# A change to a kernel

A Trainium2 kernel in Tile for eight cores. Each change is traced through the code before it is run; then its result is given, and at the end why.

## The inputs

From the reference program:

~~~python
kernel_name = 'mk_seq_postln_d1_jaxref_r4_a0f94d'
_drawn_inputs = setup_float32
def setup_float32(seed: int=0):
    np.random.seed(seed)
    _w = jnp.asarray
    def _L0_attn_setup():
        import math
        import jax, jax.numpy as jnp
        import numpy as np
        D = 256
        NH = 16
        DH = D // NH
        def _rope(q, k, base=10000.0):
            half = q.shape[-1] // 2
            freqs = jnp.arange(half, dtype=q.dtype) / half
            theta = 1.0 / base ** freqs
            t = jnp.arange(q.shape[-2], dtype=q.dtype)
            ang = t[:, None] * theta[None, :]
            cos = jnp.cos(ang)[None, None, :, :]
            sin = jnp.sin(ang)[None, None, :, :]
            def rot(x):
                x1, x2 = (x[..., :half], x[..., half:])
                return jnp.concatenate([x1 * cos - x2 * sin, x1 * sin + x2 * cos], axis=-1)
            return (rot(q), rot(k))
        key = jax.random.key(0)
        k1, k2, k3 = jax.random.split(key, 3)
        x = jax.random.normal(k1, (2, 512, D), dtype=jnp.float32)
        s = 1.0 / math.sqrt(D)
        W_qkv = jax.random.normal(k2, (D, 3 * D), dtype=jnp.float32) * s
        W_o = jax.random.normal(k3, (D, D), dtype=jnp.float32) * s
        return {'x': x, 'W_qkv': W_qkv, 'W_o': W_o}
    _L0_attn_in = _L0_attn_setup()
    def _L0_ffn_setup():
        import jax, jax.numpy as jnp
        import numpy as np
        IN_DIM = 256
        OUT_DIM = 256
        NUM_EXPERTS = 8
        TOP_K = 2
        key = jax.random.key(0)
        ks = jax.random.split(key, 5)
        s = 1.0 / np.sqrt(IN_DIM)
        x = jax.random.normal(ks[0], (4, 512, IN_DIM), dtype=jnp.float32)
        Wg = jax.random.uniform(ks[1], (IN_DIM, NUM_EXPERTS), jnp.float32, -s, s)
        bg = jnp.zeros((NUM_EXPERTS,), jnp.float32)
        We = jax.random.uniform(ks[2], (NUM_EXPERTS, OUT_DIM, IN_DIM), jnp.float32, -s, s)
        be = jax.random.uniform(ks[3], (NUM_EXPERTS, OUT_DIM), jnp.float32, -s, s)
        return {'x': x, 'Wg': Wg, 'bg': bg, 'We': We, 'be': be}
    _L0_ffn_in = _L0_ffn_setup()
    _d = {'L0_attn_x': _L0_attn_in['x'], 'L0_attn_W_qkv': _L0_attn_in['W_qkv'], 'L0_attn_W_o': _L0_attn_in['W_o'], 'L0_ffn_Wg': _L0_ffn_in['Wg'], 'L0_ffn_bg': _L0_ffn_in['bg'], 'L0_ffn_We': _L0_ffn_in['We'], 'L0_ffn_be': _L0_ffn_in['be']}
    _x0 = _d['L0_attn_x']
    _d['L0_attn_x'] = jax.random.normal(jax.random.fold_in(jax.random.key(0), 1), (16, 1024, 256), dtype=_x0.dtype)
    del _x0
    return _d
def setup_float32(seed=0):
    import zlib
    import numpy as np
    out = dict(_drawn_inputs(seed))
    spreads = {'L0_ffn_bg': (0.0, 0.1)}
    factors = {}
    for name, (base, spread) in spreads.items():
        noise = np.random.default_rng([zlib.crc32(name.encode()), seed]).standard_normal(out[name].shape)
        drawn = base * np.exp(spread * noise) if base else spread * noise
        out[name] = jnp.asarray(drawn.astype(out[name].dtype))
    for name, factor in factors.items():
        out[name] = (out[name] * factor).astype(out[name].dtype)
    return out
def setup_inputs():
    return {k: jnp.asarray(v).astype(jnp.bfloat16) for k, v in setup_float32(0).items()}
~~~

## The kernel

This version passes the check below.

~~~python
import numpy as np
import ml_dtypes
import concourse.bass as bass
import concourse.tile as tile
from concourse import mybir
from concourse.mybir import ActivationFunctionType as AF
from concourse.mybir import AluOpType as ALU
BF = mybir.dt.bfloat16
F32 = mybir.dt.float32
NB, T, D, NH, NE = 2, 1024, 256, 16, 8
NT = T // 128
PE = mybir.EngineType.PE
def input_shard_spec():
    return {"L0_attn_x": (("core_a", "core_b", "hbm"), None, None)}
def _const_table():
    p = np.arange(128)
    d = p % 16
    theta = 1.0 / (10000.0 ** ((d % 8) / 8.0))
    ang = np.arange(T)[None, :] * theta[:, None]
    cos = np.cos(ang)
    sin = np.where(d < 8, -1.0, 1.0)[:, None] * np.sin(ang)
    ident = np.eye(128)
    ix = np.zeros((128, 2, 264))
    ix[:, 0, 0:128] = ident
    ix[:, 1, 128:256] = ident
    small = np.concatenate([ident, ix.reshape(128, -1)], axis=1)
    even = ((p // 16) % 2 == 0).astype(np.float64)
    msk = np.stack([even, 1.0 - even], axis=1)
    return (
        np.concatenate([small, msk], axis=1).astype(ml_dtypes.bfloat16),
        np.concatenate([cos, sin], axis=1).astype(ml_dtypes.bfloat16),
    )
def kernel(tc, ins, outs):
    nc = tc.nc
    x_in, wqkv_in, wo_in = ins["L0_attn_x"], ins["L0_attn_W_qkv"], ins["L0_attn_W_o"]
    wg_in, bg_in, we_in, be_in = ins["L0_ffn_Wg"], ins["L0_ffn_bg"], ins["L0_ffn_We"], ins["L0_ffn_be"]
    out = outs[0]
    small_np, cs_np = _const_table()
    small_d = nc.inline_tensor(small_np, name="small_consts")
    cs_d = nc.inline_tensor(cs_np, name="rope_consts")
    PSUM = bass.MemoryType.PSUM
    with (
        tc.tile_pool(name="const", bufs=1) as cp,
        tc.tile_pool(name="work", bufs=3) as wp,
        tc.tile_pool(name="probs", bufs=20) as pp,
        tc.tile_pool(name="ps_s", bufs=3, space=PSUM) as ps_s,
        tc.tile_pool(name="ps_m", bufs=2, space=PSUM) as ps_m,
    ):
        xs = [cp.tile([128, NT, D], BF, name=f"x{b}") for b in range(NB)]
        wq = cp.tile([128, 2, 768], BF, name="wqkv")
        wsw = cp.tile([128, 2, 512], BF, name="wsw")
        sm = cp.tile([128, 128 + 528 + 2], BF, name="sm")
        cs = cp.tile([128, 2, T], BF, name="cs")
        wox = cp.tile([128, 2, 264], BF, name="wox")
        wg = cp.tile([128, 2, NE], BF, name="wg")
        be = cp.tile([NE, D], BF, name="be")
        bgr = cp.tile([1, NE], BF, name="bgr")
        we_nat = cp.tile([128, NE, 2, D], BF, name="we_nat")
        weT = cp.tile([128, 2, NE, D], BF, name="weT")
        xv = [x_in[b].rearrange("(t p) d -> p t d", p=128) for b in range(NB)]
        nc.sync.dma_start(out=xs[0][:, 0:2, :], in_=xv[0][:, 0:2, :])
        nc.scalar.dma_start(out=wq[:], in_=wqkv_in[:, :].rearrange("(k p) o -> p k o", p=128))
        nc.sync.dma_start(out=sm[:], in_=small_d[:, :])
        nc.scalar.dma_start(out=cs[:], in_=cs_d[:, :].rearrange("p (c t) -> p c t", c=2))
        nc.sync.dma_start(out=xs[0][:, 2:4, :], in_=xv[0][:, 2:4, :])
        nc.sync.dma_start(out=xs[0][:, 4:8, :], in_=xv[0][:, 4:8, :])
        nc.sync.dma_start(out=wox[:, :, 0:256], in_=wo_in[:, :].rearrange("(k p) o -> p k o", p=128))
        nc.sync.dma_start(out=wg[:], in_=wg_in[:, :].rearrange("(k p) e -> p k e", p=128))
        nc.sync.dma_start(out=be[:], in_=be_in[:, :])
        nc.sync.dma_start(out=bgr[:], in_=bg_in[:].unsqueeze(0))
        nc.sync.dma_start(out=xs[1][:], in_=xv[1])
        nc.sync.dma_start(out=we_nat[:], in_=we_in[:, :, :].rearrange("e (c p) i -> p e c i", p=128))
        ident = sm[:, 0:128]
        ix = sm[:, 128:656].rearrange("p (k o) -> p k o", k=2)
        mskb = sm[:, 656:658]
        msk = cp.tile([128, 2], F32, name="msk")
        neg1 = cp.tile([128, 128], BF, name="neg1")
        warm = cp.tile([128, 1], F32, name="warm")
        eps = cp.tile([128, 1], F32, name="eps")
        mhalf = cp.tile([128, 1], F32, name="mhalf")
        gs = cp.tile([128, 2, NE], F32, name="gs")
        nc.gpsimd.memset(neg1[:], -1.0)
        nc.gpsimd.memset(eps[:], 1e-5)
        nc.gpsimd.memset(mhalf[:], -0.5)
        nc.vector.memset(warm[:], 0.0)
        nc.scalar.activation(warm[:], warm[:], AF.Exp)
        nc.vector.tensor_copy(msk[:], mskb)
        xT = [cp.tile([128, 2, T], BF, name=f"xT{b}") for b in range(NB)]
        qT = [cp.tile([128, 2, T], BF, name=f"qT{b}") for b in range(NB)]
        kM = [[cp.tile([128, 2, T], BF, name=f"k{m}{b}") for m in range(2)] for b in range(NB)]
        va = [cp.tile([128, NT, NH, 17], BF, name=f"va{b}") for b in range(NB)]
        for b in range(NB):
            nc.gpsimd.memset(va[b][:, :, :, 16:17], 1.0)
        rden = cp.tile([128, NB * NT, NH], F32, name="rden")
        obuf = cp.tile([128, NB * NT, D], BF, name="obuf")
        every = cp.tile([128, 8, NB * NT, D], BF, name="every")
        wv = wq[:, :, 0:512].rearrange("p k (h s d) -> p k h s d", s=2, d=8)
        sv = wsw[:].rearrange("p k (h s d) -> p k h s d", s=2, d=8)
        for k in range(2):
            nc.vector.tensor_copy(sv[:, k, :, 0, :], wv[:, k, :, 1, :])
            nc.vector.tensor_copy(sv[:, k, :, 1, :], wv[:, k, :, 0, :])
        nc.vector.tensor_copy(ix[:, :, 256:264], wg[:])
        def mtile(shape, dtype, name):
            return ps_m.tile(shape, dtype, tag="m", name=name)
        def rstd(dst, mv):
            nc.vector.tensor_scalar(out=dst[:], in0=mv[:, 1:2], scalar1=1e-5, scalar2=None, op0=ALU.add)
            nc.gpsimd.tensor_tensor(out=dst[:], in0=dst[:], in1=mhalf[:], op=ALU.pow)
        def qkv(b, c, early=False):
            sl = slice(c * 256, (c + 1) * 256)
            tp = mtile([128, 2, 256], BF, "tp")
            for i in range(2):
                for k in range(2):
                    nc.tensor.transpose(tp[:, k, i * 128 : (i + 1) * 128], xs[b][:, 2 * c + i, k * 128 : (k + 1) * 128], ident)
            if early:
                nc.scalar.copy(xT[b][:, :, sl], tp[:])
            else:
                nc.vector.tensor_copy(xT[b][:, :, sl], tp[:])
            yield 300, True
            for g in range(2):
                for s in range(2):
                    ps = mtile([128, 2, 256], F32, "ab")
                    col = s * 256 + g * 128
                    for v, w in ((0, wq), (1, wsw)):
                        for k in range(2):
                            nc.tensor.matmul(ps[:, v, :], lhsT=w[:, k, col : col + 128], rhs=xT[b][:, k, sl], start=k == 0, stop=k == 1)
                    tt = wp.tile([128, 2, 256], BF, tag="rt", name="rt", bufs=3)
                    nc.vector.tensor_tensor(out=tt[:], in0=ps[:], in1=cs[:, :, sl], op=ALU.mult)
                    if s == 0:
                        nc.vector.tensor_tensor(out=qT[b][:, g, sl], in0=tt[:, 0, :], in1=tt[:, 1, :], op=ALU.add)
                    else:
                        kr = wp.tile([128, 256], BF, tag="kr", name="kr", bufs=3)
                        nc.vector.tensor_tensor(out=kr[:], in0=tt[:, 0, :], in1=tt[:, 1, :], op=ALU.add)
                        for m in range(2):
                            nc.vector.tensor_scalar(out=kM[b][m][:, g, sl], in0=kr[:], scalar1=msk[:, m : m + 1], scalar2=None, op0=ALU.mult)
                    yield 520, False
            ps = mtile([128, 2, 256], F32, "vp")
            for i in range(2):
                t = 2 * c + i
                for k in range(2):
                    nc.tensor.matmul(ps[:, i, :], lhsT=xT[b][:, k, t * 128 : (t + 1) * 128], rhs=wq[:, k, 512:768], start=k == 0, stop=k == 1)
            nc.vector.tensor_copy(va[b][:, 2 * c : 2 * c + 2, :, 0:16], ps[:].rearrange("p i (h d) -> p i h d", d=16))
            yield 520, False
        def prep():
            for e in range(NE):
                tp = mtile([128, 2, 256], BF, "wt")
                for oc in range(2):
                    for k in range(2):
                        nc.tensor.transpose(tp[:, k, oc * 128 : (oc + 1) * 128], we_nat[:, e, oc, k * 128 : (k + 1) * 128], ident)
                nc.vector.tensor_copy(weT[:, :, e, :], tp[:])
                yield 300, False
        def prep_gate():
            woT = wp.tile([128, 2, 256], BF, name="woT", bufs=1)
            tp = mtile([128, 2, 256], BF, "wt")
            for oc in range(2):
                for k in range(2):
                    nc.tensor.transpose(tp[:, oc, k * 128 : (k + 1) * 128], wox[:, k, oc * 128 : (oc + 1) * 128], ident)
            nc.vector.tensor_copy(woT[:], tp[:])
            yield 300, True
            ps = mtile([128, 2, 2, NE], F32, "gp")
            for k in range(2):
                for oc in range(2):
                    nc.tensor.matmul(ps[:, 0, k, :], lhsT=woT[:, oc, k * 128 : (k + 1) * 128], rhs=wg[:, oc, :], start=oc == 0, stop=oc == 1)
            nc.vector.tensor_copy(wox[:, :, 256:264], ps[:, 0])
            yield 100, True
            ps = mtile([128, 2, NE], F32, "gp2")
            for k in range(2):
                nc.tensor.matmul(ps[:, 0, :], lhsT=neg1[:], rhs=wg[:, k, :], start=k == 0, stop=k == 1)
            nc.tensor.matmul(ps[:, 1, :], lhsT=neg1[0:1, :], rhs=bgr[0:1, :], start=True, stop=True)
            nc.vector.tensor_copy(gs[:], ps[:])
            yield 100, True
        def pv_work(b, t, P):
            pv = mtile([128, NH, 17], F32, "pv")
            for hi, h in enumerate([0, 1, 2, 3, 8, 9, 10, 11, 4, 5, 6, 7, 12, 13, 14, 15]):
                g, j, par = h // 8, (h % 8) // 2, h % 2
                for kb in range(t + 1):
                    nc.tensor.matmul(pv[:, h, :], lhsT=P[kb][j // 2][:, j % 2, g * 2 + par, :], rhs=va[b][:, kb, h, :], start=kb == 0, stop=kb == t)
                if hi < NH - 1:
                    yield 27 * (t + 1), False
            bt = b * NT + t
            nc.vector.reciprocal(rden[:, bt, :], pv[:, :, 16])
            ybf = wp.tile([128, NH, 16], BF, name="ybf")
            nc.vector.tensor_tensor(out=ybf[:], in0=pv[:, :, 0:16], in1=rden[:, bt, :].unsqueeze(2).to_broadcast([128, NH, 16]), op=ALU.mult)
            active.insert(npost[0], post_work(b, t, ybf))
            npost[0] += 1
            yield 27 * (t + 1), True
        def post_work(b, t, ybf):
            while live[0] >= 3:
                yield 0, True
            live[0] += 1
            bt = b * NT + t
            yf = ybf[:].rearrange("p h d -> p (h d)")
            tp = mtile([128, 2, 128], BF, "yt")
            for k in range(2):
                nc.tensor.transpose(tp[:, k, :], yf[:, k * 128 : (k + 1) * 128], ident)
            yT = wp.tile([128, 2, 128], BF, name="yT")
            nc.vector.tensor_copy(yT[:], tp[:])
            yield 150, True
            r = mtile([128, 264], F32, "r")
            tsl = slice(t * 128, (t + 1) * 128)
            for k in range(2):
                nc.tensor.matmul(r[:], lhsT=xT[b][:, k, tsl], rhs=ix[:, k, :], start=k == 0, stop=False)
            for k in range(2):
                nc.tensor.matmul(r[:], lhsT=yT[:, k, :], rhs=wox[:, k, :], start=False, stop=k == 1)
            st = wp.tile([128, 6], F32, name="st")
            mv = wp.tile([128, 2], F32, name="mv")
            rs = wp.tile([128, 1], F32, name="rs")
            nc.vector.bn_stats(st[:], r[:, 0:256])
            nc.vector.bn_aggr(mv[:], st[:])
            rstd(rs, mv)
            x1 = wp.tile([128, 256], BF, name="x1")
            lg = wp.tile([128, NE], F32, name="lg")
            nc.vector.scalar_tensor_tensor(out=lg[:], in0=gs[:, 0, :], scalar=mv[:, 0:1], in1=r[:, 256:264], op0=ALU.mult, op1=ALU.add)
            nc.vector.tensor_scalar(out=x1[:], in0=r[:, 0:256], scalar1=mv[:, 0:1], scalar2=rs[:], op0=ALU.subtract, op1=ALU.mult)
            nc.vector.scalar_tensor_tensor(out=lg[:], in0=lg[:], scalar=rs[:], in1=gs[:, 1, :], op0=ALU.mult, op1=ALU.subtract)
            m8 = wp.tile([128, 8], F32, name="m8")
            nc.vector.max(m8[:], lg[:])
            nm = wp.tile([128, 1], F32, name="nm")
            nc.vector.tensor_scalar(out=nm[:], in0=m8[:, 0:1], scalar1=-1.0, scalar2=None, op0=ALU.mult)
            ge = wp.tile([128, NE], F32, name="ge")
            nc.scalar.activation(ge[:], lg[:], AF.Exp, bias=nm[:], scale=1.0)
            gsum = wp.tile([128, 1], F32, name="gsum")
            gw = wp.tile([128, NE], F32, name="gw")
            nc.vector.scalar_tensor_tensor(out=gw[:], in0=lg[:], scalar=m8[:, 1:2], in1=ge[:], op0=ALU.is_ge, op1=ALU.mult, accum_out=gsum[:])
            nc.vector.reciprocal(gsum[:], gsum[:])
            gf = wp.tile([128, NE], F32, name="gf")
            nc.vector.tensor_scalar(out=gf[:], in0=gw[:], scalar1=gsum[:], scalar2=None, op0=ALU.mult)
            gb = wp.tile([128, NE], BF, name="gb")
            nc.vector.tensor_copy(gb[:], gf[:])
            yield 460, True
            x1p = mtile([128, 2, 128], BF, "x1p")
            for k in range(2):
                nc.tensor.transpose(x1p[:, k, :], x1[:, k * 128 : (k + 1) * 128], ident)
            x1T = wp.tile([128, 2, 128], BF, name="x1T")
            nc.vector.tensor_copy(x1T[:], x1p[:])
            yield 150, True
            gp = mtile([NE, 128], BF, "gTp")
            nc.tensor.transpose(gp[:], gb[:], ident)
            gT = wp.tile([NE, 128], BF, name="gT")
            nc.vector.tensor_copy(gT[:], gp[:])
            yield 80, True
            acc = wp.tile([128, 256], F32, name="acc")
            bp = mtile([128, 256], F32, "bp")
            nc.tensor.matmul(bp[:], lhsT=gT[:], rhs=be[:], start=True, stop=True)
            nc.vector.tensor_tensor(out=acc[:], in0=bp[:], in1=x1[:], op=ALU.add)
            yield 120, False
            finish_gen(prep_box[0])
            for e2 in range(NE // 2):
                yp = mtile([128, 2, 256], F32, "yp")
                for k in range(2):
                    nc.tensor.matmul(yp[:], lhsT=x1T[:, k, :], rhs=weT[:, k, 2 * e2 : 2 * e2 + 2, :], start=k == 0, stop=k == 1)
                for i in range(2):
                    e = 2 * e2 + i
                    nc.vector.scalar_tensor_tensor(out=acc[:], in0=yp[:, i, :], scalar=gf[:, e : e + 1], in1=acc[:], op0=ALU.mult, op1=ALU.add)
                yield 480, False
            st2 = wp.tile([128, 6], F32, name="st2")
            mv2 = wp.tile([128, 2], F32, name="mv2")
            rs2 = wp.tile([128, 1], F32, name="rs2")
            nc.vector.bn_stats(st2[:], acc[:])
            nc.vector.bn_aggr(mv2[:], st2[:])
            rstd(rs2, mv2)
            nc.vector.tensor_scalar(out=obuf[:, bt, :], in0=acc[:], scalar1=mv2[:, 0:1], scalar2=rs2[:], op0=ALU.subtract, op1=ALU.mult)
            done_tile(bt)
            live[0] -= 1
            yield 0, False
        groups = [(0, 2), (2, 4), (4, 6), (6, 8), (8, 10), (10, 12), (12, 14), (14, 15), (15, 16)]
        finished = set()
        cc_box = []
        prep_box = []
        ov = out[:, :, :].rearrange("(r b) (t p) d -> p r b t d", b=NB, p=128)
        def done_tile(bt):
            finished.add(bt)
            for i, (lo, hi) in enumerate(groups):
                if hi - 1 == bt:
                    cc = cc_box[0]
                    inc = cc.remote_dma_broadcast_einops(every[:, :, lo:hi, :], obuf[:, lo:hi, :], remote_sem=cc.sems[i], repeat="R p t f -> S p R t f")
                    cc.wait_inc(cc.sems[i], inc, acquire=[every[:, :, lo:hi, :]])
                    b = lo // NT
                    for t in range(lo, hi):
                        nc.sync.dma_start(out=ov[:, :, b, t % NT, :], in_=every[:, :, t, :])
        units = [(b, t, kb) for b in range(NB) for t in range(NT) for kb in range(t + 1)]
        active = []
        pvq = []
        live = [0]
        npost = [0]
        def step(budget):
            spent = 0
            while pvq and spent < 900:
                try:
                    spent += next(pvq[0])[0]
                except StopIteration:
                    pvq.pop(0)
            moved = True
            visited_dep = set()
            while spent < budget and active and moved:
                moved = False
                for gen in list(active):
                    if spent >= budget:
                        break
                    if id(gen) in visited_dep:
                        continue
                    try:
                        cost, dep = next(gen)
                        spent += cost
                        moved = True
                        if dep:
                            visited_dep.add(id(gen))
                        if cost and not dep:
                            pass
                    except StopIteration:
                        if active.index(gen) < npost[0]:
                            npost[0] -= 1
                        active.remove(gen)
                        moved = True
        def finish_gen(gen):
            for _ in gen:
                pass
            if gen in active:
                if active.index(gen) < npost[0]:
                    npost[0] -= 1
                active.remove(gen)
        with tc.collective(replica_groups=[list(range(8))], shared_outs=[every[:]], sems=len(groups)) as cc, tc.manual_schedule(engines={PE}):
            cc_box.append(cc)
            chunks = {}
            for b in range(NB):
                for c in range(4):
                    chunks[(b, c)] = qkv(b, c, early=(b == 0 and c < 1))
            finish_gen(chunks[(0, 0)])
            finish_gen(chunks[(0, 1)])
            finish_gen(prep_gate())
            prep_box.append(prep())
            active.extend([chunks[(0, 2)], chunks[(0, 3)], prep_box[0], chunks[(1, 0)], chunks[(1, 1)], chunks[(1, 2)], chunks[(1, 3)]])
            Ps = {}
            for b, t, kb in units:
                if kb == 0 and t % 2 == 0:
                    finish_gen(chunks[(b, t // 2)])
                st = [ps_s.tile([128, 2, 4, 128], F32, tag="s", name="s") for _ in range(2)]
                for gi in range(4):
                    g, par = gi // 2, gi % 2
                    for j in range(4):
                        rows = slice(32 * j, 32 * j + 32)
                        nc.tensor.matmul(
                            st[j // 2][:, j % 2, gi, :],
                            lhsT=kM[b][par][rows, g, kb * 128 : (kb + 1) * 128],
                            rhs=qT[b][rows, g, t * 128 : (t + 1) * 128],
                            start=True,
                            stop=True,
                        )
                P = []
                for p in range(2):
                    pt = pp.tile([128, 2, 4, 128], BF, tag="p", name="p")
                    nc.scalar.activation(pt[:], st[p][:], AF.Exp, scale=0.25)
                    if kb == t:
                        nc.gpsimd.affine_select(out=pt[:], in_=pt[:], pattern=[[0, 8], [1, 128]], compare_op=ALU.is_ge, fill=0.0, base=0, channel_multiplier=-1)
                    P.append(pt)
                Ps.setdefault((b, t), []).append(P)
                if kb == t:
                    pvq.append(pv_work(b, t, Ps.pop((b, t))))
                step(1200)
            while active or pvq:
                step(1e9)
~~~

## The check

Each version is built for the chip and then run in the instruction-level simulator with its race detector on. The run must end, and the outputs must be finite and agree with the reference within bounds. A version can fail by a data race, a semaphore race, a deadlock, NaN or inf, wrong values, a read of memory that it has not written, or a refusal by the build. The simulator fills memory that was never written with NaN and refuses most reads of bytes that still belong to an earlier tile. Tile gives a tile its slot at its first write; tiles of one tag take their slots in the order in which the code first writes them, while other ready work may be reordered; a deadlock over slots is found when the kernel is built. The race detector takes semaphore waits and drains, with what follows from them, as order. Queue order serves between TensorE's matmuls and transposes, except in the row-tile case below; on another engine it does not order a compute instruction's write after an earlier compute instruction's read, whatever the distance. It also counts as data races, when nothing orders them, two engines on one PSUM bank and 32-partition quadrant, reads included; two matmuls from different row tiles of one tiling mode into one bank and quadrant; and two Pool instructions in which different Q7 cores both read or both write the same 16 partitions, the cores being counted from each operand's start partition. A wait on an engine's compute instruction covers its earlier compute instructions. Most reads of SBUF or PSUM bytes last written under another tensor's name are refused, padding included.

## Change 1, to the kernel above

~~~diff
--- before.py
+++ after.py
@@ -9,7 +9,8 @@
 F32 = mybir.dt.float32
 NB, T, D, NH, NE = 2, 1024, 256, 16, 8
 NT = T // 128
-PE = mybir.EngineType.PE
+ET = mybir.EngineType
+ORDERED = {ET.PE, ET.DVE, ET.Activation, ET.Pool}
 def input_shard_spec():
     return {"L0_attn_x": (("core_a", "core_b", "hbm"), None, None)}
 def _const_table():
@@ -20,9 +21,9 @@
     cos = np.cos(ang)
     sin = np.where(d < 8, -1.0, 1.0)[:, None] * np.sin(ang)
     ident = np.eye(128)
-    ix = np.zeros((128, 2, 264))
+    ix = np.zeros((128, 2, 136))
     ix[:, 0, 0:128] = ident
-    ix[:, 1, 128:256] = ident
+    ix[:, 1, 8:136] = ident
     small = np.concatenate([ident, ix.reshape(128, -1)], axis=1)
     even = ((p // 16) % 2 == 0).astype(np.float64)
     msk = np.stack([even, 1.0 - even], axis=1)
@@ -42,49 +43,55 @@
     with (
         tc.tile_pool(name="const", bufs=1) as cp,
         tc.tile_pool(name="work", bufs=3) as wp,
-        tc.tile_pool(name="probs", bufs=20) as pp,
+        tc.tile_pool(name="probs", bufs=22) as pp,
+        tc.tile_pool(name="dram", bufs=1, space=bass.MemoryType.DRAM) as dp,
         tc.tile_pool(name="ps_s", bufs=3, space=PSUM) as ps_s,
         tc.tile_pool(name="ps_m", bufs=2, space=PSUM) as ps_m,
     ):
-        xs = [cp.tile([128, NT, D], BF, name=f"x{b}") for b in range(NB)]
         wq = cp.tile([128, 2, 768], BF, name="wqkv")
         wsw = cp.tile([128, 2, 512], BF, name="wsw")
-        sm = cp.tile([128, 128 + 528 + 2], BF, name="sm")
+        sm = cp.tile([128, 128 + 272 + 2], BF, name="sm")
         cs = cp.tile([128, 2, T], BF, name="cs")
         wox = cp.tile([128, 2, 264], BF, name="wox")
+        wo = cp.tile([128, 2, 256], BF, name="wo")
         wg = cp.tile([128, 2, NE], BF, name="wg")
         be = cp.tile([NE, D], BF, name="be")
         bgr = cp.tile([1, NE], BF, name="bgr")
-        we_nat = cp.tile([128, NE, 2, D], BF, name="we_nat")
         weT = cp.tile([128, 2, NE, D], BF, name="weT")
         xv = [x_in[b].rearrange("(t p) d -> p t d", p=128) for b in range(NB)]
-        nc.sync.dma_start(out=xs[0][:, 0:2, :], in_=xv[0][:, 0:2, :])
+        xs = {}
+        for b, c in ((0, 0), (0, 1), (0, 2), (0, 3), (1, 0), (1, 1), (1, 2), (1, 3)):
+            if c % 2 == 0:
+                xt = pp.tile([128, 2, 2, D], BF, tag="p", name="x")
+            xs[b, c] = xt[:, c % 2]
+        we_nat = [pp.tile([128, 2, 2, D], BF, tag="p", name="we") for _ in range(4)]
+        nc.sync.dma_start(out=xs[0, 0], in_=xv[0][:, 0:2, :])
         nc.scalar.dma_start(out=wq[:], in_=wqkv_in[:, :].rearrange("(k p) o -> p k o", p=128))
         nc.sync.dma_start(out=sm[:], in_=small_d[:, :])
         nc.scalar.dma_start(out=cs[:], in_=cs_d[:, :].rearrange("p (c t) -> p c t", c=2))
-        nc.sync.dma_start(out=xs[0][:, 2:4, :], in_=xv[0][:, 2:4, :])
-        nc.sync.dma_start(out=xs[0][:, 4:8, :], in_=xv[0][:, 4:8, :])
-        nc.sync.dma_start(out=wox[:, :, 0:256], in_=wo_in[:, :].rearrange("(k p) o -> p k o", p=128))
+        for c in range(1, 4):
+            nc.sync.dma_start(out=xs[0, c], in_=xv[0][:, 2 * c : 2 * c + 2, :])
+        nc.sync.dma_start(out=wo[:], in_=wo_in[:, :].rearrange("(k p) o -> p k o", p=128))
         nc.sync.dma_start(out=wg[:], in_=wg_in[:, :].rearrange("(k p) e -> p k e", p=128))
         nc.sync.dma_start(out=be[:], in_=be_in[:, :])
         nc.sync.dma_start(out=bgr[:], in_=bg_in[:].unsqueeze(0))
-        nc.sync.dma_start(out=xs[1][:], in_=xv[1])
-        nc.sync.dma_start(out=we_nat[:], in_=we_in[:, :, :].rearrange("e (c p) i -> p e c i", p=128))
+        wev = we_in[:, :, :].rearrange("e (c p) i -> p e c i", p=128)
+        for i in range(4):
+            nc.sync.dma_start(out=we_nat[i][:], in_=wev[:, 2 * i : 2 * i + 2, :, :])
+        for c in range(4):
+            nc.sync.dma_start(out=xs[1, c], in_=xv[1][:, 2 * c : 2 * c + 2, :])
         ident = sm[:, 0:128]
-        ix = sm[:, 128:656].rearrange("p (k o) -> p k o", k=2)
-        mskb = sm[:, 656:658]
+        ix = sm[:, 128:400].rearrange("p (k o) -> p k o", k=2)
+        mskb = sm[:, 400:402]
         msk = cp.tile([128, 2], F32, name="msk")
         neg1 = cp.tile([128, 128], BF, name="neg1")
         warm = cp.tile([128, 1], F32, name="warm")
-        eps = cp.tile([128, 1], F32, name="eps")
         mhalf = cp.tile([128, 1], F32, name="mhalf")
         gs = cp.tile([128, 2, NE], F32, name="gs")
         nc.gpsimd.memset(neg1[:], -1.0)
-        nc.gpsimd.memset(eps[:], 1e-5)
         nc.gpsimd.memset(mhalf[:], -0.5)
         nc.vector.memset(warm[:], 0.0)
         nc.scalar.activation(warm[:], warm[:], AF.Exp)
-        nc.vector.tensor_copy(msk[:], mskb)
         xT = [cp.tile([128, 2, T], BF, name=f"xT{b}") for b in range(NB)]
         qT = [cp.tile([128, 2, T], BF, name=f"qT{b}") for b in range(NB)]
         kM = [[cp.tile([128, 2, T], BF, name=f"k{m}{b}") for m in range(2)] for b in range(NB)]
@@ -99,23 +106,24 @@
         for k in range(2):
             nc.vector.tensor_copy(sv[:, k, :, 0, :], wv[:, k, :, 1, :])
             nc.vector.tensor_copy(sv[:, k, :, 1, :], wv[:, k, :, 0, :])
-        nc.vector.tensor_copy(ix[:, :, 256:264], wg[:])
+        nc.vector.tensor_copy(msk[:], mskb)
         def mtile(shape, dtype, name):
             return ps_m.tile(shape, dtype, tag="m", name=name)
         def rstd(dst, mv):
             nc.vector.tensor_scalar(out=dst[:], in0=mv[:, 1:2], scalar1=1e-5, scalar2=None, op0=ALU.add)
             nc.gpsimd.tensor_tensor(out=dst[:], in0=dst[:], in1=mhalf[:], op=ALU.pow)
-        def qkv(b, c, early=False):
+        def qkv(b, c):
+            early = b == 0 and c == 0
             sl = slice(c * 256, (c + 1) * 256)
             tp = mtile([128, 2, 256], BF, "tp")
             for i in range(2):
                 for k in range(2):
-                    nc.tensor.transpose(tp[:, k, i * 128 : (i + 1) * 128], xs[b][:, 2 * c + i, k * 128 : (k + 1) * 128], ident)
+                    nc.tensor.transpose(tp[:, k, i * 128 : (i + 1) * 128], xs[b, c][:, i, k * 128 : (k + 1) * 128], ident)
             if early:
                 nc.scalar.copy(xT[b][:, :, sl], tp[:])
             else:
                 nc.vector.tensor_copy(xT[b][:, :, sl], tp[:])
-            yield 300, True
+            yield 270, 1
             for g in range(2):
                 for s in range(2):
                     ps = mtile([128, 2, 256], F32, "ab")
@@ -132,42 +140,46 @@
                         nc.vector.tensor_tensor(out=kr[:], in0=tt[:, 0, :], in1=tt[:, 1, :], op=ALU.add)
                         for m in range(2):
                             nc.vector.tensor_scalar(out=kM[b][m][:, g, sl], in0=kr[:], scalar1=msk[:, m : m + 1], scalar2=None, op0=ALU.mult)
-                    yield 520, False
+                    yield 530, 0
             ps = mtile([128, 2, 256], F32, "vp")
             for i in range(2):
                 t = 2 * c + i
                 for k in range(2):
                     nc.tensor.matmul(ps[:, i, :], lhsT=xT[b][:, k, t * 128 : (t + 1) * 128], rhs=wq[:, k, 512:768], start=k == 0, stop=k == 1)
             nc.vector.tensor_copy(va[b][:, 2 * c : 2 * c + 2, :, 0:16], ps[:].rearrange("p i (h d) -> p i h d", d=16))
-            yield 520, False
+            yield 530, 0
         def prep():
             for e in range(NE):
                 tp = mtile([128, 2, 256], BF, "wt")
                 for oc in range(2):
                     for k in range(2):
-                        nc.tensor.transpose(tp[:, k, oc * 128 : (oc + 1) * 128], we_nat[:, e, oc, k * 128 : (k + 1) * 128], ident)
+                        nc.tensor.transpose(tp[:, k, oc * 128 : (oc + 1) * 128], we_nat[e // 2][:, e % 2, oc, k * 128 : (k + 1) * 128], ident)
                 nc.vector.tensor_copy(weT[:, :, e, :], tp[:])
-                yield 300, False
+                yield 270, 0
         def prep_gate():
             woT = wp.tile([128, 2, 256], BF, name="woT", bufs=1)
             tp = mtile([128, 2, 256], BF, "wt")
             for oc in range(2):
                 for k in range(2):
-                    nc.tensor.transpose(tp[:, oc, k * 128 : (k + 1) * 128], wox[:, k, oc * 128 : (oc + 1) * 128], ident)
+                    nc.tensor.transpose(tp[:, oc, k * 128 : (k + 1) * 128], wo[:, k, oc * 128 : (oc + 1) * 128], ident)
             nc.vector.tensor_copy(woT[:], tp[:])
-            yield 300, True
+            nc.vector.tensor_copy(wox[:, :, 0:128], wo[:, :, 0:128])
+            nc.vector.tensor_copy(wox[:, :, 136:264], wo[:, :, 128:256])
+            nc.vector.tensor_copy(ix[:, 0, 128:136], wg[:, 0, :])
+            nc.vector.tensor_copy(ix[:, 1, 0:8], wg[:, 1, :])
+            yield 270, 1
             ps = mtile([128, 2, 2, NE], F32, "gp")
             for k in range(2):
                 for oc in range(2):
                     nc.tensor.matmul(ps[:, 0, k, :], lhsT=woT[:, oc, k * 128 : (k + 1) * 128], rhs=wg[:, oc, :], start=oc == 0, stop=oc == 1)
-            nc.vector.tensor_copy(wox[:, :, 256:264], ps[:, 0])
-            yield 100, True
+            nc.vector.tensor_copy(wox[:, :, 128:136], ps[:, 0])
+            yield 110, 0
             ps = mtile([128, 2, NE], F32, "gp2")
             for k in range(2):
                 nc.tensor.matmul(ps[:, 0, :], lhsT=neg1[:], rhs=wg[:, k, :], start=k == 0, stop=k == 1)
             nc.tensor.matmul(ps[:, 1, :], lhsT=neg1[0:1, :], rhs=bgr[0:1, :], start=True, stop=True)
             nc.vector.tensor_copy(gs[:], ps[:])
-            yield 100, True
+            yield 80, 0
         def pv_work(b, t, P):
             pv = mtile([128, NH, 17], F32, "pv")
             for hi, h in enumerate([0, 1, 2, 3, 8, 9, 10, 11, 4, 5, 6, 7, 12, 13, 14, 15]):
@@ -175,18 +187,14 @@
                 for kb in range(t + 1):
                     nc.tensor.matmul(pv[:, h, :], lhsT=P[kb][j // 2][:, j % 2, g * 2 + par, :], rhs=va[b][:, kb, h, :], start=kb == 0, stop=kb == t)
                 if hi < NH - 1:
-                    yield 27 * (t + 1), False
+                    yield 18 * (t + 1), 0
             bt = b * NT + t
             nc.vector.reciprocal(rden[:, bt, :], pv[:, :, 16])
             ybf = wp.tile([128, NH, 16], BF, name="ybf")
             nc.vector.tensor_tensor(out=ybf[:], in0=pv[:, :, 0:16], in1=rden[:, bt, :].unsqueeze(2).to_broadcast([128, NH, 16]), op=ALU.mult)
-            active.insert(npost[0], post_work(b, t, ybf))
-            npost[0] += 1
-            yield 27 * (t + 1), True
+            posts.append([post_work(b, t, ybf), unit[0] + 1])
+            yield 18 * (t + 1), 0
         def post_work(b, t, ybf):
-            while live[0] >= 3:
-                yield 0, True
-            live[0] += 1
             bt = b * NT + t
             yf = ybf[:].rearrange("p h d -> p (h d)")
             tp = mtile([128, 2, 128], BF, "yt")
@@ -194,23 +202,26 @@
                 nc.tensor.transpose(tp[:, k, :], yf[:, k * 128 : (k + 1) * 128], ident)
             yT = wp.tile([128, 2, 128], BF, name="yT")
             nc.vector.tensor_copy(yT[:], tp[:])
-            yield 150, True
+            yield 140, 1
             r = mtile([128, 264], F32, "r")
             tsl = slice(t * 128, (t + 1) * 128)
             for k in range(2):
-                nc.tensor.matmul(r[:], lhsT=xT[b][:, k, tsl], rhs=ix[:, k, :], start=k == 0, stop=False)
-            for k in range(2):
-                nc.tensor.matmul(r[:], lhsT=yT[:, k, :], rhs=wox[:, k, :], start=False, stop=k == 1)
-            st = wp.tile([128, 6], F32, name="st")
+                nc.tensor.matmul(r[:, k * 128 : k * 128 + 136], lhsT=xT[b][:, k, tsl], rhs=ix[:, k, :], start=k == 0, stop=False, skip_group_check=True)
+            for k in range(2):
+                nc.tensor.matmul(r[:], lhsT=yT[:, k, :], rhs=wox[:, k, :], start=False, stop=k == 1, skip_group_check=True)
+            st = wp.tile([128, 2, 6], F32, name="st")
             mv = wp.tile([128, 2], F32, name="mv")
             rs = wp.tile([128, 1], F32, name="rs")
-            nc.vector.bn_stats(st[:], r[:, 0:256])
+            nc.vector.bn_stats(st[:, 0, :], r[:, 0:128])
+            nc.vector.bn_stats(st[:, 1, :], r[:, 136:264])
             nc.vector.bn_aggr(mv[:], st[:])
             rstd(rs, mv)
+            lg = wp.tile([128, NE], F32, name="lg")
+            nc.vector.scalar_tensor_tensor(out=lg[:], in0=gs[:, 0, :], scalar=mv[:, 0:1], in1=r[:, 128:136], op0=ALU.mult, op1=ALU.add)
+            yield 420, -1
             x1 = wp.tile([128, 256], BF, name="x1")
-            lg = wp.tile([128, NE], F32, name="lg")
-            nc.vector.scalar_tensor_tensor(out=lg[:], in0=gs[:, 0, :], scalar=mv[:, 0:1], in1=r[:, 256:264], op0=ALU.mult, op1=ALU.add)
-            nc.vector.tensor_scalar(out=x1[:], in0=r[:, 0:256], scalar1=mv[:, 0:1], scalar2=rs[:], op0=ALU.subtract, op1=ALU.mult)
+            nc.vector.tensor_scalar(out=x1[:, 0:128], in0=r[:, 0:128], scalar1=mv[:, 0:1], scalar2=rs[:], op0=ALU.subtract, op1=ALU.mult)
+            nc.vector.tensor_scalar(out=x1[:, 128:256], in0=r[:, 136:264], scalar1=mv[:, 0:1], scalar2=rs[:], op0=ALU.subtract, op1=ALU.mult)
             nc.vector.scalar_tensor_tensor(out=lg[:], in0=lg[:], scalar=rs[:], in1=gs[:, 1, :], op0=ALU.mult, op1=ALU.subtract)
             m8 = wp.tile([128, 8], F32, name="m8")
             nc.vector.max(m8[:], lg[:])
@@ -218,120 +229,140 @@
             nc.vector.tensor_scalar(out=nm[:], in0=m8[:, 0:1], scalar1=-1.0, scalar2=None, op0=ALU.mult)
             ge = wp.tile([128, NE], F32, name="ge")
             nc.scalar.activation(ge[:], lg[:], AF.Exp, bias=nm[:], scale=1.0)
+            yield 0, 1
             gsum = wp.tile([128, 1], F32, name="gsum")
             gw = wp.tile([128, NE], F32, name="gw")
             nc.vector.scalar_tensor_tensor(out=gw[:], in0=lg[:], scalar=m8[:, 1:2], in1=ge[:], op0=ALU.is_ge, op1=ALU.mult, accum_out=gsum[:])
             nc.vector.reciprocal(gsum[:], gsum[:])
-            gf = wp.tile([128, NE], F32, name="gf")
-            nc.vector.tensor_scalar(out=gf[:], in0=gw[:], scalar1=gsum[:], scalar2=None, op0=ALU.mult)
             gb = wp.tile([128, NE], BF, name="gb")
-            nc.vector.tensor_copy(gb[:], gf[:])
-            yield 460, True
-            x1p = mtile([128, 2, 128], BF, "x1p")
+            nc.vector.tensor_scalar(out=gb[:], in0=gw[:], scalar1=gsum[:], scalar2=None, op0=ALU.mult)
+            yield 0, 1
+            x1p = mtile([128, 3, 128], BF, "x1p")
             for k in range(2):
                 nc.tensor.transpose(x1p[:, k, :], x1[:, k * 128 : (k + 1) * 128], ident)
+            nc.tensor.transpose(x1p[0:NE, 2, :], gb[:], ident)
+            gT = wp.tile([NE, 128], BF, name="gT")
+            nc.vector.tensor_copy(gT[:], x1p[0:NE, 2, :])
             x1T = wp.tile([128, 2, 128], BF, name="x1T")
-            nc.vector.tensor_copy(x1T[:], x1p[:])
-            yield 150, True
-            gp = mtile([NE, 128], BF, "gTp")
-            nc.tensor.transpose(gp[:], gb[:], ident)
-            gT = wp.tile([NE, 128], BF, name="gT")
-            nc.vector.tensor_copy(gT[:], gp[:])
-            yield 80, True
-            acc = wp.tile([128, 256], F32, name="acc")
-            bp = mtile([128, 256], F32, "bp")
-            nc.tensor.matmul(bp[:], lhsT=gT[:], rhs=be[:], start=True, stop=True)
-            nc.vector.tensor_tensor(out=acc[:], in0=bp[:], in1=x1[:], op=ALU.add)
-            yield 120, False
+            nc.vector.tensor_copy(x1T[:], x1p[:, 0:2, :])
+            gd = dp.tile([NE, 128], BF, name=f"gd{bt}", tag=f"gd{bt}")
+            nc.sync.dma_start(out=gd[:], in_=gT[:])
+            G = wp.tile([128, NE, 128], BF, name="G")
+            nc.sync.dma_start(out=G[:], in_=gd[:].unsqueeze(0).to_broadcast([128, NE, 128]))
+            yield 210, 4
+            xg = wp.tile([128, 2, NE, 128], BF, name="xg", bufs=2)
+            nc.vector.tensor_tensor(
+                out=xg[:],
+                in0=x1T[:].unsqueeze(2).to_broadcast([128, 2, NE, 128]),
+                in1=G[:].unsqueeze(1).to_broadcast([128, 2, NE, 128]),
+                op=ALU.mult,
+            )
+            yield 0, 1
             finish_gen(prep_box[0])
-            for e2 in range(NE // 2):
-                yp = mtile([128, 2, 256], F32, "yp")
+            yp = mtile([128, 256], F32, "yp")
+            nc.tensor.matmul(yp[:], lhsT=gT[:], rhs=be[:], start=True, stop=False, skip_group_check=True)
+            for k in range(2):
+                nc.tensor.matmul(yp[:, k * 128 : (k + 1) * 128], lhsT=x1T[:, k, :], rhs=ident, start=False, stop=False, skip_group_check=True)
+            for e in range(NE):
                 for k in range(2):
-                    nc.tensor.matmul(yp[:], lhsT=x1T[:, k, :], rhs=weT[:, k, 2 * e2 : 2 * e2 + 2, :], start=k == 0, stop=k == 1)
-                for i in range(2):
-                    e = 2 * e2 + i
-                    nc.vector.scalar_tensor_tensor(out=acc[:], in0=yp[:, i, :], scalar=gf[:, e : e + 1], in1=acc[:], op0=ALU.mult, op1=ALU.add)
-                yield 480, False
+                    nc.tensor.matmul(yp[:], lhsT=xg[:, k, e, :], rhs=weT[:, k, e, :], start=False, stop=e == NE - 1 and k == 1, skip_group_check=True)
+                if e % 2 == 1 and e < NE - 1:
+                    yield 530, 0
             st2 = wp.tile([128, 6], F32, name="st2")
             mv2 = wp.tile([128, 2], F32, name="mv2")
             rs2 = wp.tile([128, 1], F32, name="rs2")
-            nc.vector.bn_stats(st2[:], acc[:])
+            nc.vector.bn_stats(st2[:], yp[:])
             nc.vector.bn_aggr(mv2[:], st2[:])
             rstd(rs2, mv2)
-            nc.vector.tensor_scalar(out=obuf[:, bt, :], in0=acc[:], scalar1=mv2[:, 0:1], scalar2=rs2[:], op0=ALU.subtract, op1=ALU.mult)
+            yield 530, -1
+            nc.vector.tensor_scalar(out=obuf[:, bt, :], in0=yp[:], scalar1=mv2[:, 0:1], scalar2=rs2[:], op0=ALU.subtract, op1=ALU.mult)
             done_tile(bt)
-            live[0] -= 1
-            yield 0, False
+            yield 0, 0
         groups = [(0, 2), (2, 4), (4, 6), (6, 8), (8, 10), (10, 12), (12, 14), (14, 15), (15, 16)]
-        finished = set()
         cc_box = []
         prep_box = []
+        stores = []
         ov = out[:, :, :].rearrange("(r b) (t p) d -> p r b t d", b=NB, p=128)
+        def flush_stores():
+            while stores:
+                lo, hi = stores.pop(0)
+                for t in range(lo, hi):
+                    nc.sync.dma_start(out=ov[:, :, lo // NT, t % NT, :], in_=every[:, :, t, :])
         def done_tile(bt):
-            finished.add(bt)
             for i, (lo, hi) in enumerate(groups):
                 if hi - 1 == bt:
                     cc = cc_box[0]
                     inc = cc.remote_dma_broadcast_einops(every[:, :, lo:hi, :], obuf[:, lo:hi, :], remote_sem=cc.sems[i], repeat="R p t f -> S p R t f")
                     cc.wait_inc(cc.sems[i], inc, acquire=[every[:, :, lo:hi, :]])
-                    b = lo // NT
-                    for t in range(lo, hi):
-                        nc.sync.dma_start(out=ov[:, :, b, t % NT, :], in_=every[:, :, t, :])
-        units = [(b, t, kb) for b in range(NB) for t in range(NT) for kb in range(t + 1)]
-        active = []
+                    flush_stores()
+                    stores.append((lo, hi))
+        units = [(b, t, kb) for b in range(NB) for t in range(NT) for kb in [t] + list(range(t))]
+        unit = [0]
         pvq = []
-        live = [0]
-        npost = [0]
+        posts = []
+        chores = []
+        def advance(ent):
+            try:
+                cost, away = next(ent[0])
+            except StopIteration:
+                return None
+            if away > 0:
+                ent[1] = unit[0] + away
+            return cost, away
         def step(budget):
             spent = 0
-            while pvq and spent < 900:
-                try:
-                    spent += next(pvq[0])[0]
-                except StopIteration:
+            late = []
+            for ent in list(posts[:4]):
+                if spent >= budget:
+                    break
+                while ent[1] <= unit[0] and spent < budget:
+                    res = advance(ent)
+                    if res is None:
+                        posts.remove(ent)
+                        break
+                    spent += res[0]
+                    if res[1] < 0:
+                        late.append(ent)
+                        break
+            pvs = 0
+            while pvq and pvq[0][1] <= unit[0] and pvs < 700 and spent < budget:
+                res = advance(pvq[0])
+                if res is None:
                     pvq.pop(0)
-            moved = True
-            visited_dep = set()
-            while spent < budget and active and moved:
-                moved = False
-                for gen in list(active):
-                    if spent >= budget:
+                else:
+                    pvs += res[0]
+                    spent += res[0]
+            while chores and spent < budget:
+                ent = chores[0]
+                if ent[1] > unit[0]:
+                    if len(chores) < 2 or chores[1][1] > unit[0]:
                         break
-                    if id(gen) in visited_dep:
-                        continue
-                    try:
-                        cost, dep = next(gen)
-                        spent += cost
-                        moved = True
-                        if dep:
-                            visited_dep.add(id(gen))
-                        if cost and not dep:
-                            pass
-                    except StopIteration:
-                        if active.index(gen) < npost[0]:
-                            npost[0] -= 1
-                        active.remove(gen)
-                        moved = True
+                    ent = chores[1]
+                res = advance(ent)
+                if res is None:
+                    chores.remove(ent)
+                else:
+                    spent += res[0]
+            for ent in late:
+                if advance(ent) is None:
+                    posts.remove(ent)
+            return spent
         def finish_gen(gen):
             for _ in gen:
                 pass
-            if gen in active:
-                if active.index(gen) < npost[0]:
-                    npost[0] -= 1
-                active.remove(gen)
-        with tc.collective(replica_groups=[list(range(8))], shared_outs=[every[:]], sems=len(groups)) as cc, tc.manual_schedule(engines={PE}):
+        with tc.collective(replica_groups=[list(range(8))], shared_outs=[every[:]], sems=len(groups)) as cc, tc.manual_schedule(engines=ORDERED):
             cc_box.append(cc)
-            chunks = {}
-            for b in range(NB):
-                for c in range(4):
-                    chunks[(b, c)] = qkv(b, c, early=(b == 0 and c < 1))
+            chunks = {(b, c): qkv(b, c) for b in range(NB) for c in range(4)}
             finish_gen(chunks[(0, 0)])
-            finish_gen(chunks[(0, 1)])
-            finish_gen(prep_gate())
+            gate = prep_gate()
             prep_box.append(prep())
-            active.extend([chunks[(0, 2)], chunks[(0, 3)], prep_box[0], chunks[(1, 0)], chunks[(1, 1)], chunks[(1, 2)], chunks[(1, 3)]])
+            chores.extend([[g, 0] for g in [gate, chunks[(0, 1)], chunks[(0, 2)], chunks[(0, 3)], prep_box[0], chunks[(1, 0)], chunks[(1, 1)], chunks[(1, 2)], chunks[(1, 3)]]])
             Ps = {}
-            for b, t, kb in units:
-                if kb == 0 and t % 2 == 0:
+            for u, (b, t, kb) in enumerate(units):
+                unit[0] = u
+                if u == 2:
+                    finish_gen(gate)
+                if kb == t and t % 2 == 0:
                     finish_gen(chunks[(b, t // 2)])
                 st = [ps_s.tile([128, 2, 4, 128], F32, tag="s", name="s") for _ in range(2)]
                 for gi in range(4):
@@ -352,9 +383,11 @@
                     if kb == t:
                         nc.gpsimd.affine_select(out=pt[:], in_=pt[:], pattern=[[0, 8], [1, 128]], compare_op=ALU.is_ge, fill=0.0, base=0, channel_multiplier=-1)
                     P.append(pt)
-                Ps.setdefault((b, t), []).append(P)
-                if kb == t:
-                    pvq.append(pv_work(b, t, Ps.pop((b, t))))
-                step(1200)
-            while active or pvq:
+                Ps.setdefault((b, t), {})[kb] = P
+                if (kb == t - 1) or t == 0:
+                    pvq.append([pv_work(b, t, Ps.pop((b, t))), u + (2 if t else 3)])
+                step(1300)
+            while posts or pvq or chores:
+                unit[0] += 1
                 step(1e9)
+            flush_stores()
~~~

### Trace

1. The diff, in order.
- `ORDERED = {PE, DVE, Activation, Pool}` replaces `{PE}` in `manual_schedule`.
- `ix` becomes [128,2,136], overlapping in columns 128..135; `sm` shrinks to 402 columns.
- `probs` goes to 22 bufs; a DRAM pool appears. `xs` (4 tiles) and `we_nat` (4 tiles) move to tag "p".
- `wo` is new; `wox` is laid out as 128/8/128. `eps` goes; the `msk` copy moves later.
- `pv_work` appends to `posts`; the `live` limit goes.
- `post_work`: split `r`, `skip_group_check`, `x1p` [128,3,128], `gT` via DRAM to `G`, `xg`, and one accumulating `yp` that yields while open.
- The scheduler is rewritten as `posts`, `pvq`, `chores`, with `late`; stores are delayed.

2. Is the accumulation in `r` right? k=0 has start=True on columns 0..135 and clears the whole bank's bits. k=1 covers 128..263 without start: 128..135 add, 136..263 overwrite. The `wox` matmuls then add over all 264. By the Trainium skill's PSUM page a matmul without `first_mm` adds where bits are set and overwrites where clear, so this is right. `yp`: `be` starts over all 256 columns, identity and experts add. Right.

3. Who writes the moved operands? `wox[:, :, 0:128]`, `136:264` and `128:136` are all written in `prep_gate`, and `ix` columns 128:136 of row 0 and 0:8 of row 1 too. The inline table put the identity elsewhere in those rows. The gate is finished by u == 2, before any post. `gd` is written by a DMA from `gT` and read into `G`, both Tile tiles, so a dependency is tracked. `bn_stats` over two halves of 128 have equal counts. These close.

4. Space. Removed: `xs` 8 KiB and `we_nat` 8 KiB. Added: two "p" slots of 2 KiB, `xg` 2 x 4 KiB, `G` 3 x 2 KiB, `wo` 1 KiB. Net growth is about 3 KiB, far from the limit. PSUM: 3 x 2 banks for "s" and 2 banks for "m", 8 in all, unchanged.

5. Tag "p": 8 initial tiles, 2 more per unit. At u10 22 prob tiles were written; pv0..pv2 have freed 12 by u8 and x(0,0/1) 2. About 16 are live of 22. At u13, 28 + 8 - 18 = 18. No stall there.

6. Tag "m" has two slots: `tc.tile_pool(name="ps_m", bufs=2, ...)`. `pv`, `r` and `yp` stay open over yields, and now DVE keeps program order as well as PE. Question: can two open tiles be followed in program order by the first write of a third? The scheduler is run by hand with budget 1300 for the answer.

7. Units: t=0 is u0, t=1 u1-2, t=2 u3-5, t=3 u6-9, t=4 u10-14. Each `pv_work` is queued at its last unit with `u + (2 if t else 3)`: pv0 ready at 3, pv1 at 4, pv2 at 7, pv3 at 11, pv4 at 16.
- u0: gate 270, chunk(0,1) 270, both away.
- u1: gate 110 and 80, ends; chunk(0,1) three times 530.
- u2: chunk(0,1) ends; chunk(0,2) 270.
- u3: pv0 whole, 16 x 18 = 288; post0 from 4; chunk(0,2) 530 twice.
- u4: post0 `yt`, to 5; pv1 whole, 576; post1 from 5; chunk(0,2) 530 twice.
- u5: post0 `r`, 420, late; post1 `yt`, to 6; chunk(0,2) ends; chunk(0,3) 270; late post0 reads `r` out, to 6. Two slots suffice: `r` plus one cycling.
- u6: post0 gate weights, to 7; post1 `r`, late; chunk(0,3) 530 twice; post1 to 7.
- u7: post0 `x1p`, 210, away 4, to 11; post1 to 8; pv2 at 54 a step stops at 13 x 54 = 702, open; chunk(0,3) 530 uses the other slot.
- u8: post1 `x1p`, to 12; pv2 ends; post2 from 9; chunk(0,3) 530 twice.
- u9: post2 `yt`, to 10; prep five times.
- u10: post2 `r`, late; prep ends; chunk(1,0) 270; late post2, to 11.

8. The next units are the critical ones.
- u11: post0 `xg`, `yield 0, 1`, to 12; post1 stands at 12; post2 gate weights, to 12. pv3 is ready: 72 a step, and `pvs < 700` stops it after 10 steps at 720. `pv3` has 10 of 16 heads and holds one "m" slot. chunk(1,0) 530 twice cycles the other and gives it back.
- u12: post0 allocates `yp` in the second slot and yields `530, 0`; away 0 leaves it ready, so it repeats: 530, 1060, 1590. Experts 0..5 are done, `yp` is open. Spent is past 1300: `posts` breaks, `pvq` is not advanced, chores do not run. `pv3` and `yp` are both open.
- u13: post0 does experts 6 and 7, statistics, `yield 530, -1`: it goes in `late`, and the read `nc.vector.tensor_scalar(out=obuf[:, bt, :], in0=yp[:]...` is not yet issued. post1 does `xg`, no "m" tile. post2, at 12, with spent 530, goes on to `x1p = mtile([128, 3, 128], BF, "x1p")` and its transposes. That is a third live "m" tile.

9. Does any release precede it? `x1p` needs a slot from `pv3` or `yp`. `pv3` needs six more heads on PE, issued after these transposes, and then its DVE reads. `yp` needs the `obuf` read on DVE, issued in `late`, after `nc.vector.tensor_copy(gT[:], x1p[0:NE, 2, :])`, which waits for those transposes. Both PE and DVE are in `ORDERED`, so neither later instruction can move ahead. The slot is waited on by an instruction that stands in front of both releases: a cycle.

10. Could the slot be given at the `tile()` call or shared? A tile takes its slot at first write, and the transposes are that write. `spent < budget` holds (530), `posts[:4]` includes post2, and no `live` limit holds it back. Nothing closes it.

11. Weighing: values, operands and space look sound in steps 2 to 5. The forecast is a deadlock over the two "m" slots at unit 13, certain on any schedule that keeps the printed order and found when the kernel is built.

Verdict before the run: it deadlocks (chance of passing: 4 in 100).

### Result

The version deadlocked.

~~~text
concourse.bass_interp.DeadlockException: Deadlock detected!
Tile x1p_1107 (needed by I-1108, InstMatmult from kernel.py::242) is waiting for a slot of tag 'm' of pool 'ps_m' (bufs=2); all of that tag's slots are held by pv_974, yp_1056.
If the tiles on a line above must be live at the same time, raise bufs= for their tag or give some of them another tag.
Core 0, ins I-1109, InstMatmult from kernel.py::242 deadlocked waiting for instruction I-1108, InstMatmult from kernel.py::242 to start in instruction I-1109
Core 0, ins I-1110, InstMatmult from kernel.py::243 deadlocked waiting for instruction I-1109, InstMatmult from kernel.py::242 to start in instruction I-1110
Core 0, ins I-1110, InstMatmult from kernel.py::243 deadlocked waiting for instruction I-1108, InstMatmult from kernel.py::242 to start in instruction I-1110
Core 0, ins I-1112, InstTensorCopy from kernel.py::245 deadlocked waiting for instruction I-1109, InstMatmult from kernel.py::242 to complete in instruction I-1112
Core 0, ins I-1112, InstTensorCopy from kernel.py::245 deadlocked waiting for instruction I-1108, InstMatmult from kernel.py::242 to complete in instruction I-1112
Core 0, ins I-1112, InstTensorCopy from kernel.py::245 deadlocked waiting for instruction I-1110, InstMatmult from kernel.py::243 to complete in instruction I-1112
Core 0, ins I-1114, InstTensorCopy from kernel.py::247 deadlocked waiting for instruction I-1109, InstMatmult from kernel.py::242 to complete in instruction I-1114
Core 0, ins I-1114, InstTensorCopy from kernel.py::247 deadlocked waiting for instruction I-1108, InstMatmult from kernel.py::242 to complete in instruction I-1114
Core 0, ins I-1114, InstTensorCopy from kernel.py::247 deadlocked waiting for instruction I-1112, InstTensorCopy from kernel.py::245 to start in instruction I-1114
Core 0, ins I-1116, InstDMACopy from kernel.py::249 deadlocked waiting for instruction I-111
~~~

## Trying a fix

Steps 8 and 9 found it: x1p_1107, first written by I-1108 at kernel.py::242, is post2's third tile of tag 'm'; pv_974 is pv3 and yp_1056 is post0's, filling bufs=2. A repair must close one held tile before opening another, and bound likewise 'p' slots and active posts.

~~~diff
--- before.py
+++ after.py
@@ -182,4 +182,6 @@
             yield 80, 0
         def pv_work(b, t, P):
+            flush_late()
+            pv_open[0] = True
             pv = mtile([128, NH, 17], F32, "pv")
             for hi, h in enumerate([0, 1, 2, 3, 8, 9, 10, 11, 4, 5, 6, 7, 12, 13, 14, 15]):
@@ -193,4 +195,6 @@
             ybf = wp.tile([128, NH, 16], BF, name="ybf")
             nc.vector.tensor_tensor(out=ybf[:], in0=pv[:, :, 0:16], in1=rden[:, bt, :].unsqueeze(2).to_broadcast([128, NH, 16]), op=ALU.mult)
+            pv_open[0] = False
+            held[0] -= t + 1
             posts.append([post_work(b, t, ybf), unit[0] + 1])
             yield 18 * (t + 1), 0
@@ -204,4 +208,5 @@
             nc.vector.tensor_copy(yT[:], tp[:])
             yield 140, 1
+            settle()
             r = mtile([128, 264], F32, "r")
             tsl = slice(t * 128, (t + 1) * 128)
@@ -260,4 +265,5 @@
             yield 0, 1
             finish_gen(prep_box[0])
+            settle()
             yp = mtile([128, 256], F32, "yp")
             nc.tensor.matmul(yp[:], lhsT=gT[:], rhs=be[:], start=True, stop=False, skip_group_check=True)
@@ -302,4 +308,7 @@
         posts = []
         chores = []
+        late = []
+        pv_open = [False]
+        held = [0]
         def advance(ent):
             try:
@@ -310,8 +319,14 @@
                 ent[1] = unit[0] + away
             return cost, away
+        def flush_late():
+            while late:
+                advance(late.pop(0))
+        def settle():
+            while pv_open[0]:
+                advance(pvq[0])
+            flush_late()
         def step(budget):
             spent = 0
-            late = []
-            for ent in list(posts[:4]):
+            for ent in list(posts[:3]):
                 if spent >= budget:
                     break
@@ -344,7 +359,5 @@
                 else:
                     spent += res[0]
-            for ent in late:
-                if advance(ent) is None:
-                    posts.remove(ent)
+            flush_late()
             return spent
         def finish_gen(gen):
@@ -365,4 +378,7 @@
                 if kb == t and t % 2 == 0:
                     finish_gen(chunks[(b, t // 2)])
+                while held[0] > 9:
+                    if advance(pvq[0]) is None:
+                        pvq.pop(0)
                 st = [ps_s.tile([128, 2, 4, 128], F32, tag="s", name="s") for _ in range(2)]
                 for gi in range(4):
@@ -384,4 +400,5 @@
                         nc.gpsimd.affine_select(out=pt[:], in_=pt[:], pattern=[[0, 8], [1, 128]], compare_op=ALU.is_ge, fill=0.0, base=0, channel_multiplier=-1)
                     P.append(pt)
+                held[0] += 1
                 Ps.setdefault((b, t), {})[kb] = P
                 if (kb == t - 1) or t == 0:
~~~

Before r or yp opens, an open pv and late reads are finished; pv flushes late reads first. Other work then meets at most one held 'm' tile. Nine held units plus the next and two x tiles need 22 'p' slots; three posts match bufs=3. No space is added. The remaining risks are xg with bufs=2, if three posts bunch, and value or race faults that the build deadlock hid. Chance of passing: 77 in 100.

The patched version passed the check.

The run confirms that the build no longer deadlocks and that values and races hold in the simulator; the patched version was not run on a chip. It cures the fault but orders more than needed. "A repair must" overstates: two tiles may stay open as long as no third is first written ahead of both releases, and the message shows only 'm' short. `held` and `posts[:3]` are unproven alone. The patch gives up spreading some `pv` heads; `xg` stays unguarded.

## Why change 1 failed

The deciding rule is that Tile gives a slot at the first write, met here by the fixed program order of `ORDERED`; the build's message confirms it. Before the change each expert `yp` was read into `acc` before its yield, and `r` was read out before its yield too, so only `pv` stayed open and the second slot could cycle.

On a chip. The build stops while the instructions are being ordered, so no program exists and nothing reaches a chip.

The trace in hindsight. The forecast was right, by the real cause. Steps 8 and 9 decided it.

Step 4 is false: "Net growth is about 3 KiB" omits the removed `acc` (three of 1 KiB) and 512 bytes of `sm`; the net is a fall of about half a KiB. Its "far from the limit" is false too: the SBUF tiles of the failing version, `every` alone 64 KiB, sum to about 206 KiB per partition, and the Trainium skill's SBUF page gives about 208 KiB usable.

Step 5 is false: "About 16 are live of 22" omits two `we` tiles freed by the five prep trips at u9, giving 14. "28 + 8 - 18 = 18" omits four tiles that the first eight heads of `pv3` free, giving 14. "x(0,0/1) 2" is one tile; x(0,2/3) is the other freed one.

Values and races of the failing version were not run; the patched version passed on both.

To carry over. When a scheduler of generators is changed under fixed program order, list which tiles of each tag stay open over a yield, and check by running the units by hand whether all slots can be open when another tile of that tag is first written ahead of their last reads.
